# A change to a kernel

A Trainium2 kernel in raw Bass. Each change is traced through the code before it is run; then its result is given, and at the end why.

## The inputs

The reference program's inputs, by name, type and shape:

~~~text
x: float32 [8, 512, 256]
cond_256: float32 [8, 64]
cond_64: float32 [8, 64]
L0_cond_input_basis: float32 [64, 256]
L0_cond_mode_to_rank: float32 [64, 64]
L0_cond_output_basis: float32 [64, 256]
L0_ffn_router_w: float32 [256, 8]
L0_ffn_w1: float32 [8, 256, 512]
L0_ffn_w2: float32 [8, 512, 256]
L1_cond_q_right: float32 [4, 64]
L1_cond_spectral_gate: float32 [1, 1, 1, 64]
L1_ffn_wqkv: float32 [2, 256, 1536]
L1_ffn_q_scale: float32 [2, 64]
L1_ffn_k_scale: float32 [2, 64]
L1_ffn_wo: float32 [2, 512, 256]
L1_ffn_ln_g: float32 [2, 256]
L1_ffn_ln_b: float32 [2, 256]
L1_ffn_w1: float32 [2, 256, 1364]
L1_ffn_b1: float32 [2, 1364]
L1_ffn_w2: float32 [2, 682, 256]
L1_ffn_b2: float32 [2, 256]
~~~

## The kernel

This version passes the check below. Parts that the changes do not touch are left out, as marked.

~~~python
from contextlib import ExitStack
import concourse.bass as bass
from concourse import mybir
from concourse.alu_op_type import AluOpType as ALU
import numpy as np
F32 = mybir.dt.float32
BF16 = mybir.dt.bfloat16
U32 = mybir.dt.uint32
ACT = mybir.ActivationFunctionType
AX = mybir.AxisListType
P = 128
B, T, D = 8, 512, 256
DC = D // P
NW = T // P
K = 64
# ... lines 16 to 24 left out
N_MADE = 19
L = 2
H, DH = 8, 64
# ... lines 28 to 33 left out
LN_EPS = 1e-5
# ... lines 35 to 48 left out
        def st(kind, g=None, w=w):
# ... lines 50 to 61 left out
        return dict(kind=kind, s=s, l=l, **kw)
# ... lines 63 to 87 left out
USES = dict(qkv=3, turn=2, turn_o=1, wo=1, mean=1, var=1, gate=1, value=1, down=1, load=DC, rotate=DC, out=2)
def number(steps, c):
    out = []
    for st in steps:
        st = dict(st)
        kind, s = st["kind"], st["s"]
        st["use"] = c.take("use", USES.get(kind, 0))
        if kind in ("qkv", "rope", "norm", "turn", "turn_o"):
            st["win"] = c.take("win_" + kind, 1)
        if kind in ("score", "turn_p", "pv"):
# ... lines 98 to 103 left out
        for what in ("qkv", "turn", "turn_o", "wo", "gate", "value", "load"):
            st[what + "_use"] = c.n.get("last_" + what)
        st["x_use"] = c.n.get(f"last_x{s}")
        if kind in USES:
            c.n["last_" + kind] = st["use"] + USES[kind] - 1
        if kind in ("rotate", "down"):
# ... lines 110 to 112 left out
def schedule():
# ... lines 114 to 126 left out
    for what in ("turn", "turn_o"):
        assert c.n["last_" + what] - start["last_" + what] == per["use"]
    last = number(front([]) + section((1, 1), None, ffn_steps(0, 1) + out_steps(0))
                  + [x for x in ffn_steps(1, 1) if x] + out_steps(1), Counter(start))
    return first, body, last, per
def build(nc, x, cond_256, cond_64, L0_cond_input_basis, L0_cond_mode_to_rank, L0_cond_output_basis,
# ... lines 133 to 135 left out
    first, body, last, per = schedule()
# ... lines 137 to 139 left out
    assert per["pick"] == LOADS
    assert USE % NP == 0 and WIN % 4 == 0 and GRP % 4 == 0
    ITER = B // 2
    slots_x = nc.dram_tensor("slots_x", [SLOTS, XW], F32, kind="Internal").ap()
    slots_y = nc.dram_tensor("slots_y", [TILES * P, D], F32, kind="Internal").ap()
    SY = slots_y.rearrange("(t p) d -> t p d", p=P)
    x1 = nc.dram_tensor("x_after_moe", [B, P, NW, D], F32, kind="Internal").ap()
    with ExitStack() as whole:
# ... lines 148 to 151 left out
        sb, _, sem = scope(whole)
        ident = sb("ident", [P, P])
        mean_w = sb("mean_w", [P, P])
        ident_bf = sb("ident_bf", [P, P], BF16)
        mask = sb("mask", [P, 2, 2, 2 * P], BF16)
        tabs = sb("tabs", [P, L, 4, NW, DH])
        rot = sb("rot", [P, DC, D])
        wqkv = sb("wqkv", [P, L, DC, 3 * INNER])
        wo = sb("wo", [P, L, IC, D])
        w1 = sb("w1", [P, L, DC, 2 * HID])
        w2 = sb("w2", [P, L, NJ, D])
        lng = sb("lng", [P, L, DC])
        b1 = sb("b1", [P, L, 2, NJ])
        b2 = sb("b2", [P, L, DC])
        consts = sb("consts", [P, 4])
# ... lines 167 to 169 left out
        x1tok = sb("x1tok", [P, NW, D])
# ... lines 171 to 176 left out
        w2m = sb_e("w2m", [P, E, FC, D])
        tile_row = sb_e("tile_row", [1, TILES], U32)
        tile_expert = sb_e("tile_expert", [1, TILES], U32)
        with ExitStack() as st:
            sb, ps, sem = scope(st)
            rw = sb("rw", [P, DC, E])
            lnb = sb("lnb", [P, L, DC])
            b1raw = sb("b1raw", [P, L, 2, NJ])
            basis = sb("basis", [K, D])
# ... lines 186 to 188 left out
            outb = sb("outb", [K, D + E])
            outbT = sb("outbT", [P, DC, K])
            c256 = sb("c256", [P, B])
# ... lines 192 to 198 left out
            pace = sb("pace", [P, 10])
            prod = sb("prod", [K, K])
            srow = sb("srow", [K, 1])
            qr = sb("qr", [P, 4])
            nql = sb("nql", [P, 4])
            nqr = sb("nqr", [P, 4])
# ... lines 205 to 211 stand in the diff
            cterm = sb("cterm", [P, 4, 4])
            rtab = sb("rtab", [P, 4, NW, DH])
            sc = sb("sc", [P, L, 4, DH])
            iota_i = sb("iota_i", [P, E + 1], mybir.dt.int32)
            region_i = sb("region_i", [P, E + 1], mybir.dt.int32)
            lim_i = sb("lim_i", [P, T * B // P], mybir.dt.int32)
# ... lines 218 to 222 left out
            earlier = sb("earlier", [P, P], BF16)
            ones = sb("ones", [P, P])
            ones_bf = sb("ones_bf", [P, P], BF16)
            zero = sb("zero", [P, XW])
            xin = [sb(f"xin{i}", [P, NW, D]) for i in range(2)]
# ... lines 228 to 230 left out
            xo = [sb(f"xo{i}", [P, 2, NW, XW]) for i in range(2)]
            lg = sb("lg", [P, NW, E])
            m8 = sb("m8", [P, NW, 8])
            i8 = sb("i8", [P, NW, 8], U32)
            i8f = sb("i8f", [P, NW, 2])
            gap = sb("gap", [P, NW])
            eg = sb("eg", [P, NW])
            den = sb("den", [P, NW])
# ... lines 239 to 258 left out
            xb = ps("xb", [P, NW, 512])
            tb = [ps(f"tb{i}", [P, 512]) for i in range(2)]
            pb = ps("pb", [P, 512])
            rk = ps("rk", [P, 512])
            lnb_b = xb[:, 0, :]
            basis_in = sem("basis_in")
            ffn_w1_in = sem("ffn_w1_in")
            small_in = sem("small_in")
# ... lines 267 to 272 stand in the diff
            x_copied = sem("x_copied")
            proj_full = sem("proj_full_r")
            projT_done = sem("projT_done")
            hid_full = sem("hid_full")
            hidT_done = sem("hidT_done")
            hits_ready = sem("hits_ready")
# ... lines 279 to 284 left out
            passed = sem("passed")
            totals = sem("totals")
            pads_ready = sem("pads_ready")
            padded = sem("padded")
            lnb_full = sem("lnb_full")
            chain = sem("chain")
# ... lines 291 to 297 stand in the diff
                    n = [0]
                    def small_load(dst, src, eng=sp):
                        eng.dma_start(dst, src, allow_slow_non_contiguous=True).then_inc(small_in, 16)
                        n[0] += 1
                    sp.dma_start(raw[:, :], L0_cond_mode_to_rank).then_inc(basis_in, 16)
                    sp.dma_start(basis[:, :], L0_cond_input_basis).then_inc(basis_in, 16)
                    sp.dma_start(outb[:, 0:D], L0_cond_output_basis).then_inc(basis_in, 16)
                    for half in range(2):
                        small_load(c256[half * K:(half + 1) * K, :], cond_256.rearrange("b k -> k b"))
                        small_load(qr[half * K:(half + 1) * K, :], L1_cond_q_right.rearrange("q k -> k q"))
                        small_load(gate[half * K:(half + 1) * K, :],
# ... lines 309 to 311 left out
                    small_load(rtab[:, :, :, :], rotary.rearrange("k (w p) d -> p k w d", p=P))
                    for l in range(L):
                        for kind, src in ((0, L1_ffn_q_scale), (2, L1_ffn_k_scale)):
                            small_load(sc[:, l, kind, :], src[l].partition_broadcast(P))
                            small_load(sc[:, l, kind + 1, 0:DH // 2],
                                       src[l, DH // 2:DH].partition_broadcast(P))
                            small_load(sc[:, l, kind + 1, DH // 2:DH],
                                       src[l, 0:DH // 2].partition_broadcast(P))
# ... lines 320 to 322 left out
                    assert n[0] == N_SMALL, n[0]
                    for par in range(2):
                        sp.dma_start(xin[par][:, :, :], XROW[par]).then_inc(x_in[par], 16)
                    for l in range(L):
# ... lines 327 to 333 left out
                    for l in range(L):
# ... lines 335 to 352 left out
                    sp.wait_ge(layer_weights, 16 * 4 * L)
                @block.gpsimd
                def _(pool):
                    pool.memset(ident[:, :], 0.0).then_inc(made, 1)
                    pool.memset(ones[:, :], 1.0).then_inc(made, 1)
                    pool.memset(below[:, :], 0.0).then_inc(made, 1)
                    pool.memset(mask[:, :, :, :], 0.0).then_inc(made, 1)
                    pool.memset(earlier[:, :], 1.0).then_inc(made, 1)
                    pool.memset(ones_bf[:, :], 1.0).then_inc(made, 1)
                    pool.memset(zero[:, :], 0.0).then_inc(made, 1)
                    pool.iota(iota_i[:, :], [[1, E + 1]], base=0, channel_multiplier=0).then_inc(made, 1)
                    pool.iota(region_i[:, :], [[REGION, E + 1]], base=0, channel_multiplier=0).then_inc(made, 1)
                    pool.iota(lim_i[:, :], [[P, T * B // P]], base=0, channel_multiplier=0).then_inc(made, 1)
                    pool.iota(off_i[:, :], [[P, TILES]], base=0, channel_multiplier=0).then_inc(made, 1)
                    pool.iota(spare_idx[:, :], [[P, SPARE]], base=E * REGION, channel_multiplier=1).then_inc(made, 1)
                    pool.wait_ge(made, 12)
                    pool.affine_select(out=earlier[:, :], in_=earlier[:, :], compare_op=ALU.is_gt, fill=0.0,
                                       base=0, pattern=[[1, P]], channel_multiplier=-1).then_inc(made, 1)
                    pool.affine_select(out=ident[:, :], in_=ident[:, :], compare_op=ALU.not_equal, fill=1.0,
                                       base=0, pattern=[[-1, P]], channel_multiplier=1).then_inc(made, 1)
                    pool.affine_select(out=below[:, :], in_=below[:, :], compare_op=ALU.is_ge, fill=-1.0,
                                       base=0, pattern=[[1, K]], channel_multiplier=-1).then_inc(made, 1)
                    for par in range(2):
                        cur = mask[:, par, :, par * P:(par + 1) * P]
                        prev = mask[:, par, :, (1 - par) * P:(2 - par) * P]
                        pool.affine_select(out=cur, in_=cur, compare_op=ALU.is_ge, fill=MASKED, base=0,
                                           pattern=[[0, 2], [-1, P]], channel_multiplier=1).then_inc(made, 1)
                        pool.affine_select(out=prev, in_=prev, compare_op=ALU.is_ge, fill=MASKED, base=0,
                                           pattern=[[0, 2], [1, P]], channel_multiplier=-1).then_inc(made, 1)
                    def scatter(n, par):
                        pool.wait_ge(slot_ready, n + 2)
                        pool.wait_ge(xo_copied, n + 2)
                        pool.wait_ge(passed, n + 1)
                        pool.tensor_tensor(pace[:, 8:9], pace[:, 6:7], pace[:, 7:8], ALU.add).then_inc(passed, 1)
                        for k in range(2):
                            for w in range(NW):
                                g = k * NW + w
# ... lines 390 to 395 stand in the diff
                            in_=zero[:, :], in_offset=None).then_inc(scattered[n % 2], 16)
                    pool.wait_ge(v_prep, 3)
                    with pool.Fori(0, B // 2) as i:
                        for par in range(2):
                            scatter(i * 2 + par, par)
                    for s in scattered:
                        pool.wait_ge(s, 16 * G * (B // 2) + 16 * SPARE // 2)
                @block.tensor
                def _(pe):
                    pe.wait_ge(basis_in, 16 * 3)
                    pe.wait_ge(made, N_MADE)
# ... lines 407 to 411 left out
                    done(pe.transpose(pb[0:K, 0:K], raw[:, :], ident[0:K, 0:K]))
                    for c in range(DC):
                        pe.transpose(tb[0][:, c * K:(c + 1) * K], outb[:, c * P:(c + 1) * P], ident[0:K, 0:K])
                    for c in range(DC):
                        mm = pe.transpose(tb[1][:, c * K:(c + 1) * K], basis[:, c * P:(c + 1) * P], ident[0:K, 0:K])
                    done(mm)
                    assert n[0] == 3
                    def turn_x(par, n):
                        pe.wait_ge(x_in[par], n * 16 + 16)
                        for c in range(DC):
                            for w in range(NW):
                                mm = pe.transpose(tb[c][:, w * P:(w + 1) * P], xin[par][:, w, c * P:(c + 1) * P],
                                                  ident[:, :])
                            mm.then_inc(x_full, 1)
                    shifts_of = [(l, side, j) for l in range(L) for side in range(2) for j in range(NJ)]
# ... lines 427 to 432 left out
                    for k in range(K):
                        pe.wait_ge(v_prep, 3 + 3 * k)
                        pe.matmul(rk[0:K, k:K + k + 1], ident[0:K, k:k + 1].to_broadcast([K, K]), aug[:, k:K + k + 1],
# ... lines 436 to 438 left out
                        if k == K // 2 - 1:
                            pe.wait_ge(small_in, 16 * N_SMALL)
                            pe.wait_ge(ffn_w1_in, 16 * L)
# ... lines 442 to 446 left out
                    pe.wait_ge(v_prep, base)
                    pe.transpose(rk[0:K, 0:K], aug[:, K:2 * K], ident[0:K, 0:K]).then_inc(pe_prep, 1)
                    pe.wait_ge(v_prep, base + 1)
                    pe.matmul(pb[0:K, 0:K], rawT[:, :], UT[:, :], start=True, stop=True).then_inc(pe_prep, 1)
                    pe.wait_ge(v_prep, base + 3)
                    pe.matmul(rk[0:K, 0:1], prod[:, :], ones[0:K, 0:1], start=True, stop=True).then_inc(pe_prep, 1)
                    pe.wait_ge(small_in, 16 * N_SMALL)
# ... lines 454 to 456 left out
                    def rank(b):
# ... lines 458 to 461 left out
                        pe.matmul(out_, ones_bf[:, :], hits_before[:, :].unsqueeze(1).to_broadcast([P, G, E]),
# ... lines 463 to 468 left out
                    def sequence(i, par, last):
# ... lines 470 to 474 left out
                        if not last:
# ... lines 476 to 481 left out
                        for w in range(NW):
                            mm = pe.matmul(xb[:, w, 0:D + E], hidT[:, w * P:(w + 1) * P], outb[:, :],
                                           start=True, stop=True)
                        mm.then_inc(xo_full, 1)
                    pe.wait_ge(v_prep, base + 11)
# ... lines 487 to 496 left out
                def _(v):
                    n = [0]
                    def step(ins):
                        n[0] += 1
                        ins.then_inc(v_prep, 1)
                        v.wait_ge(v_prep, n[0])
                    v.wait_ge(made, N_MADE)
# ... lines 504 to 507 left out
                    v.tensor_copy(aug[:, K:2 * K], ident[0:K, 0:K])
                    step(v.tensor_scalar(prod[:, :], ident[0:K, 0:K], 1e-4, None, ALU.mult))
                    step(v.tensor_tensor(aug[:, 0:K], rk[0:K, 0:K], prod[:, :], ALU.add))
                    v.memset(mtr[:, K:P], 0.0)
                    for k, (s, n_) in enumerate(((xo_copied, 1), (passed, 1))):
                        v.memset(pace[:, k:k + 1], 0.0).then_inc(s, n_)
# ... lines 514 to 517 left out
                    step(v.memset(small[:, :], 0.0))
                    for k in range(K):
                        step(v.tensor_scalar(small[:, 1:2], aug[:, k:k + 1], below[:, k:k + 1], None, ALU.mult))
# ... lines 521 to 523 left out
                        step(v.tensor_scalar(row[:, live], rk[0:K, live], small[:, 1:2], None, ALU.mult))
                        step(v.scalar_tensor_tensor(aug[:, live], row[:, live], small[:, 0:1], aug[:, live],
                                                    ALU.mult, ALU.add))
                    v.wait_ge(lnb_full, 1)
                    v.wait_ge(small_b, 16 * 4 * L)
                    full_j = NJ - 1
                    pmv = lnb_b[:, 0:2 * L * NJ].rearrange("p (l s j) -> p l s j", l=L, s=2)
                    v.tensor_tensor(b1[:, :, :, 0:full_j], pmv[:, :, :, 0:full_j], b1raw[:, :, :, 0:full_j], ALU.add)
                    v.tensor_tensor(b1[0:HJ[-1], :, :, full_j:NJ], pmv[0:HJ[-1], :, :, full_j:NJ],
                                    b1raw[0:HJ[-1], :, :, full_j:NJ], ALU.add)
                    v.wait_ge(pe_prep, 3 + K + 1)
                    step(v.tensor_copy(UT[:, :], rk[0:K, 0:K]))
                    v.wait_ge(pe_prep, 3 + K + 2)
                    step(v.tensor_copy(mtr[:, 0:K], pb[0:K, 0:K]))
# ... lines 538 to 544 stand in the diff
                    v.wait_ge(pe_prep, 3 + K + 3)
                    step(v.tensor_scalar(small[:, 7:8], rk[0:K, 0:1], 0.0, 2.0, ALU.is_ge, ALU.mult))
                    step(v.tensor_scalar(small[:, 8:9], small[:, 7:8], -1.0, small[:, 6:7], ALU.add, ALU.mult))
                    step(v.tensor_scalar(srow[:, :], small[:, 8:9], small[:, 4:5], None, ALU.mult))
                    v.wait_ge(pe_prep, 3 + K + 4)
                    step(v.tensor_copy(outb[:, D:D + E], pb[0:K, 0:E]))
                    v.tensor_copy(iota8[:, 0:E], iota_i[:, 0:E])
                    for dst, src in ((region, region_i), (limit, lim_i),
                                     (offset, off_i)):
                        v.tensor_copy(dst[:, :], src[:, :])
# ... lines 555 to 557 left out
                    def link(b, ins):
                        m[0] += 1
                        ins.then_inc(chain, 1)
                        v.wait_ge(chain, b * CH + m[0])
                    def place(b, par):
                        v.wait_ge(rank_full, b + 1)
                        mine = hits[:, bass.ds(b, 1), :, :].rearrange("p o g e -> p (o g) e")
                        link(b, v.tensor_tensor(cand[:, :, :], rk[:, 0:G * E].rearrange("p (g e) -> p g e", g=G),
                                                region[:, 0:E].unsqueeze(1).to_broadcast([P, G, E]), ALU.add))
                        v.tensor_tensor(cand[:, :, :], cand[:, :, :], mine, ALU.mult)
                        link(b, v.tensor_reduce(hit_sum[:, :], mine.rearrange("p g e -> p e g"), AX.X, ALU.add))
                        link(b, v.tensor_reduce(slot_now[:, :], cand[:, :, :], AX.X, ALU.add))
                        v.tensor_tensor(hits_before[:, :], hits_before[:, :], hit_sum[:, :], ALU.add)
                        v.tensor_copy(slot[:, bass.ds(b, 1), :].rearrange("p o g -> p (o g)"), slot_now[:, :])
                        v.tensor_copy(idx[1 - par][:, :], slot_now[:, :]).then_inc(slot_ready, 1)
                    with v.Fori(0, B // 2) as i:
                        for par in range(2):
# ... lines 575 to 577 left out
                            v.tensor_scalar(projT[:, :], pb[0:K, :], c256[0:K, bass.ds(b, 1)], None, ALU.mult
# ... lines 579 to 584 left out
                            v.tensor_copy(lg[:, :, :], xb[:, :, D:D + E]).then_inc(lg_taken, 1)
                            v.wait_ge(lg_taken, b + 1)
                            v.memset(pace[:, 9:10], 0.0)
                            for w in range(NW):
                                last = v.max(m8[:, w, :], lg[:, w, :])
                            link(b, last)
                            v.tensor_tensor(gap[:, :], m8[:, :, 1], m8[:, :, 0], ALU.subtract).then_inc(gap_done, 1)
                            for w in range(NW):
                                last = v.max_index(i8[:, w, :], m8[:, w, :], lg[:, w, :])
                            link(b, last)
                            link(b, v.tensor_copy(i8f[:, :, :], i8[:, :, 0:2]))
                            for k in range(2):
                                last = v.tensor_tensor(
                                    hits[:, bass.ds(b + 1, 1), k * NW:(k + 1) * NW, :].rearrange("p o g e -> p (o g) e"),
                                    iota8[:, 0:E].unsqueeze(1).to_broadcast([P, NW, E]),
                                    i8f[:, :, k:k + 1].to_broadcast([P, NW, E]), ALU.is_equal)
                            last.then_inc(hits_ready, 1)
                            v.wait_ge(exp_done, b + 1)
                            link(b, v.tensor_scalar(den[:, :], eg[:, :], 1.0, 2.0, ALU.add, ALU.mult))
                            link(b, v.reciprocal(den[:, :], den[:, :]))
                            v.wait_ge(scattered[par], i * 16 * G + 16 * SPARE // 2)
                            v.tensor_copy(xo[par][:, 0, :, D], den[:, :])
                            link(b, v.tensor_tensor(xo[par][:, 1, :, D], eg[:, :], den[:, :], ALU.mult))
                            v.wait_ge(xo_copied, b + 2)
                            v.tensor_copy(xo[par][:, 1, :, 0:D], xo[par][:, 0, :, 0:D])
                            assert m[0] == CH, m[0]
# ... lines 611 to 614 left out
                    v.tensor_tensor(pad_start[:, :], count[0:1, :], region[0:1, 0:E], ALU.add).then_inc(pads_ready, 1)
                    link(B, v.tensor_tensor(over[:, :, :], count[:, :].unsqueeze(2).to_broadcast([P, E, T * B // P]),
                                            limit[:, :].unsqueeze(1).to_broadcast([P, E, T * B // P]), ALU.is_gt))
                    link(B, v.tensor_reduce(tiles[:, 0:E], over[:, :, :], AX.X, ALU.add))
                    link(B, v.tensor_copy(end[:, 0:1], tiles[:, 0:1]))
                    for e in range(1, E):
                        link(B, v.tensor_tensor(end[:, e:e + 1], end[:, e - 1:e], tiles[:, e:e + 1], ALU.add))
                    v.memset(begin[:, 0:1], 0.0)
                    link(B, v.tensor_copy(begin[:, 1:E + 1], end[:, 0:E]))
                    link(B, v.tensor_scalar(end[:, :], begin[:, :], float(P), None, ALU.mult))
                    link(B, v.tensor_tensor(shift[:, :], region[:, :], end[:, :], ALU.subtract))
                    tt_ = [1, TILES, E + 1]
                    link(B, v.tensor_tensor(tile_a[:, :, :], offset[0:1, :].unsqueeze(2).to_broadcast(tt_),
                                            end[0:1, :].unsqueeze(1).to_broadcast(tt_), ALU.is_ge))
                    link(B, v.tensor_tensor(tile_b[:, :, 0:E], tile_a[:, :, 0:E], tile_a[:, :, 1:E + 1], ALU.subtract))
                    link(B, v.tensor_copy(tile_b[:, :, E:E + 1], tile_a[:, :, E:E + 1]))
                    link(B, v.tensor_tensor(tile_a[:, :, :], tile_b[:, :, :],
                                            iota8[0:1, :].unsqueeze(1).to_broadcast(tt_), ALU.mult))
                    link(B, v.tensor_reduce(tile_f[:, :], tile_a[:, :, :], AX.X, ALU.add))
                    link(B, v.tensor_copy(tile_expert[:, :], tile_f[:, :]))
                    link(B, v.tensor_tensor(tile_a[:, :, :], tile_b[:, :, :],
                                            shift[0:1, :].unsqueeze(1).to_broadcast(tt_), ALU.mult))
                    link(B, v.tensor_reduce(tile_f[:, :], tile_a[:, :, :], AX.X, ALU.add))
                    v.tensor_tensor(tile_row[:, :], tile_f[:, :], offset[0:1, :], ALU.add)
                    link(B, v.tensor_tensor(
                        cand_all[:, :, :], hits[:, 1:B + 1, :, :].rearrange("p b g e -> p (b g) e"),
                        shift[:, 0:E].unsqueeze(1).to_broadcast([P, B * G, E]), ALU.mult))
# ... lines 642 to 697 stand in the diff
                        for side in range(2):
                            f = side * HID
                            full_j = (NJ - 1) * P
                            a.dma_start(b1raw[:, l, side, 0:NJ - 1],
                                        L1_ffn_b1[l, f:f + full_j].rearrange("(j p) -> p j", p=P),
                                        allow_slow_non_contiguous=True).then_inc(small_b, 16)
# ... lines 704 to 711 left out
                    def sequence(i, par, last):
                        b = i * 2 + par
                        if not last:
                            copy_x(b + 1)
                        a.wait_ge(lg_taken, b + 1)
                        a.wait_ge(scattered[par], i * 16 * G + 16 * SPARE // 2)
# ... lines 718 to 738 stand in the diff
            xt = [sb(f"xt{i}", [P, XW]) for i in range(NB)]
            xs = [sb(f"xs{i}", [P, DC, P]) for i in range(2)]
            tanh = [sb(f"tanh{i}", [P, F]) for i in range(2)]
            hp = [sb(f"hp{i}", [P, F]) for i in range(2)]
            hT = [sb(f"hT{i}", [P, FC, P]) for i in range(2)]
            yt = [sb(f"yt{i}", [P, D]) for i in range(NB)]
# ... lines 745 to 766 left out
            with nc.Block() as block:
                @block.sync
                def _(sp):
# ... lines 770 to 776 left out
                    def one(t, k, i, left):
                        sp.wait_ge(y_copied, t + 3)
                        sp.dma_start(SY[t], yt[k][:, :]).then_inc(y_stored[k], 16)
                        if left > NB:
# ... lines 781 to 785 left out
                def _(pe):
                    def turn_x(t, k, n):
                        pe.wait_ge(tile_in[k], n * 16 + 16)
                        for c in range(DC):
                            mm = pe.transpose(xb[k % 2][:, c, :], xt[k][:, c * P:(c + 1) * P], ident[:, :])
# ... lines 791 to 800 left out
                    def one(t, k, i, left):
                        if left > 2:
                            turn_x(t + 2, (k + 2) % NB, i + (k + 2) // NB)
                        pe.wait_ge(hp_ready, t + 1)
                        for j in range(FC):
                            mm = pe.transpose(tb[k % 2][:, j, :], hp[k % 2][:, j * P:(j + 1) * P], ident[:, :])
                        mm.then_inc(t_full, 1)
                        if left > 1:
# ... lines 809 to 814 left out
                        for j in range(FC):
                            mm = pe.matmul(yb[k % 2][:, 0:D], hT[k % 2][:, j, :],
# ... lines 817 to 825 left out
                def _(v):
# ... lines 827 to 829 left out
                    def silu(t, k):
                        v.wait_ge(tanh_done, t + 1)
                        v.scalar_tensor_tensor(hp[k % 2][:, :], tanh[k % 2][:, :], 1.0, ub[k % 2][:, :],
                                               ALU.add, ALU.mult).then_inc(hp_ready, 1)
                    def one(t, k, i, left):
                        if left > 1:
# ... lines 836 to 838 left out
                        v.tensor_scalar(yt[k][:, :], yb[k % 2][:, 0:D], xt[k][:, D:D + 1], None, ALU.mult
# ... lines 840 to 843 left out
                def _(a):
# ... lines 845 to 848 left out
                    def act(t, k):
                        a.wait_ge(u_full, t + 1)
                        a.activation(tanh[k % 2][:, :], ub[k % 2][:, :], ACT.Tanh, scale=0.5).then_inc(tanh_done, 1)
                    def one(t, k, i, left):
                        if left > 2:
# ... lines 854 to 856 left out
                        if left > 1:
# ... lines 858 to 863 left out
        with ExitStack() as st:
# ... lines 865 to 874 left out
            ss = sb("ssum", [P, 2 * H])
# ... lines 876 to 888 left out
            on = sb("on", [P, INNER])
# ... lines 890 to 898 left out
            sc = [ps(f"sc{i}", [P, 2, 2 * P]) for i in range(2)]
# ... lines 900 to 957 left out
            with nc.Block() as block:
                @block.sync
                def _(sp):
# ... lines 961 to 964 left out
                    def one(st, i, last_out=False, fetch_first=False):
                        if st["kind"] == "pick" and st["k"] == TOP - 1:
                            n = i * 2 + st["pick"]
                            sp.wait_ge(picked[TOP - 1], at(st["pick"], i, LOADS, 16 * NW, 16 * NW))
# ... lines 969 to 1130 left out
                def _(a):
                    a.preload_act_table_set("natural_log_exp_and_others")
                    def one(st, i):
                        kind, s, u = st["kind"], st["s"], st["use"]
                        l, w = st.get("l"), st.get("w")
                        if kind in ("load", "rotate"):
                            for c in range(DC):
                                o = wait_full(a, u + c, i)
                                dst = x1T[:, c, :] if kind == "load" else xT[s][:, c, 1:T + 1]
                                a.copy(dst, o[:, :]).then_inc(proj_taken[(u + c) % NP], 1)
                        elif kind == "qkv":
                            wait(a, parts_ready, at(st["win"], i, WIN, 2, -2))
                            for k in range(3):
# ... lines 1144 to 1146 left out
                                dst = raw[:, st["win"] % 2, k, :] if k < 2 else vv[:, st["win"] % 4, :]
                                a.copy(dst, o[:, :]).then_inc(proj_taken[(u + k) % NP], 1)
                        elif kind == "norm":
                            win = st["win"]
                            a.wait_ge(floored, at(win, i, WIN, 1, 1))
                            a.activation(lns[:, :], ss[:, :], ACT.Ln, scale=LN_SHIFT).then_inc(logged, 1)
# ... lines 1153 to 1155 left out
                        elif kind == "turn":
                            wait(a, s_full, at(st["win"], i, WIN, 4))
                            for k in range(2):
                                o = wait_full(a, u + k, i)
                                dst = kT[:, :, st["win"] % 2, :] if k else qT[:, :, :]
                                a.copy(dst, o[:, :].rearrange("p (c t) -> p c t", c=IC)
                                       ).then_inc(proj_taken[(u + k) % NP], 1)
                        elif kind == "score":
# ... lines 1164 to 1167 left out
                            for hh in range(2):
                                head = head_of(st["g"], hh)
                                ins = a.activation(prob[:, g % 4, hh, 0:n], sc[g % 2][:, hh, 0:n], ACT.Exp,
                                                   bias=nm[:, g % 4, hh:hh + 1],
                                                   accum_out=rs[:, st["win"] % 2, head:head + 1])
                            ins.then_inc(exp_done, 1)
# ... lines 1174 to 1183 left out
                        elif kind == "var":
                            o = wait_full(a, u, i)
                            a.activation(lnv[:, :], o[:, :], ACT.Ln, bias=consts[:, 0:1]).then_inc(proj_taken[u % NP], 1)
                            wait_taken(a, u, i)
                            a.activation(rstd[:, :], lnv[:, :], ACT.Exp, scale=-0.5).then_inc(rstd_ready, 1)
# ... lines 1189 to 1201 left out
                def _(pool):
                    for s in range(2):
                        ins = pool.memset(xT[s][:, :, 0:1], 0.0)
                    ins.then_inc(edge, 1)
# ... lines 1206 to 1208 left out
                    def one(st, i):
                        kind = st["kind"]
                        if kind == "pick":
                            n, k = st["pick"], st["k"]
                            if k == 0:
                                pool.wait_ge(loaded, at(n, i, LOADS, 16, 16))
                                pool.tensor_tensor(rows[:, :], y_row[:, bass.ds(i * LOADS + n, 1), :].rearrange(
                                    "p o g -> p (o g)"), no_rows[:, :], ALU.add).then_inc(rows_ready, 1)
                                pool.wait_ge(rows_ready, at(n, i, LOADS, 1, 1))
                            else:
                                pool.wait_ge(picked[k - 1], at(n, i, LOADS, 16 * NW, 16 * NW))
                            pool.wait_ge(passed, at(n, i, LOADS, 2, k + 1))
                            pool.tensor_tensor(pace[:, 0:1], pace[:, 1:2], pace[:, 1:2], ALU.add).then_inc(passed, 1)
                            for w in range(NW):
                                g = k * NW + w
                                pool.indirect_dma_start(
                                    out=x1tok[:, w, :], out_offset=None, in_=slots_y,
                                    in_offset=bass.IndirectOffsetOnAxis(ap=rows[:, g:g + 1], axis=0),
                                    compute_op=ALU.add).then_inc(picked[k], 16)
# ... lines 1228 to 1254 left out
                def _(v):
                    v.memset(outt[:, :, :], 0.0).then_inc(saved, 16)
                    def one(st, i):
                        kind, s, u = st["kind"], st["s"], st["use"]
                        l, w = st.get("l"), st.get("w")
                        if kind == "rope":
                            win = st["win"]
                            wait(v, rope_done, at(win, i, WIN, 2))
                            for k in range(2):
# ... lines 1264 to 1268 left out
                                for half in range(2):
                                    d0, s0 = half * DH // 2, (1 - half) * DH // 2
                                    t = tabs[:, l, 2 * k + 1, w, d0:d0 + DH // 2].unsqueeze(1).to_broadcast([P, H, DH // 2])
                                    ins = v.tensor_tensor(sw[:, :, d0:d0 + DH // 2], src[:, :, s0:s0 + DH // 2], t,
                                                          ALU.mult)
                                ins.then_inc(parts_ready, 1)
                        elif kind == "norm":
# ... lines 1276 to 1280 left out
                            v.tensor_scalar(ss[:, :], ss[:, :], NORM_FLOOR, None, ALU.max).then_inc(floored, 1)
# ... lines 1282 to 1299 left out
                        elif kind == "wo":
                            o = wait_full(v, u, i)
                            x_ = xT[s][:, st["c"], 1:T + 1]
                            v.tensor_tensor(x_, o[:, :], x_, ALU.add).then_inc(proj_taken[u % NP], 1)
                        elif kind == "mean":
                            o = wait_full(v, u, i)
                            for c in range(DC):
                                ins = v.tensor_tensor(xc[:, c, :], xs(s, c), o[:, :], ALU.subtract)
                            ins.then_inc(proj_taken[u % NP], 1)
# ... lines 1309 to 1313 left out
                        elif kind == "value":
# ... lines 1315 to 1318 left out
                            v.scalar_tensor_tensor(hid[0:HJ[j], j, :], o[0:HJ[j], :], b1[0:HJ[j], l, 0, j:j + 1],
                                                   gb[0:HJ[j], j, :], ALU.add, ALU.mult).then_inc(proj_taken[u % NP], 1)
# ... lines 1321 to 1334 left out
def rotary_tables():
    f = np.float32
    half = np.arange(0, DH, 2, dtype=f)
# ... lines 1338 to 1343 left out
    scale = np.power(base[None, :], power[:, None]).astype(f)
    scale = np.concatenate([scale, scale], axis=-1)
# ... lines 1346 to 1368 left out
~~~

## The check

Each version is built for the chip and then run in the instruction-level simulator with its race detector on. The run must end, and the outputs must be finite and agree with the reference within bounds. A version can fail by a data race, a semaphore race, a deadlock, NaN or inf, wrong values, a read of memory that it has not written, or a refusal by the build. The simulator fills memory that was never written with NaN and refuses most reads of bytes that still belong to an earlier tile.

## Change 1, to the kernel above

~~~diff
--- before.py
+++ after.py
@@ -205,7 +205,7 @@
             ql = sb("ql", [P, 4])
             gate = sb("gate", [P, 1])
             ss = sb("ss", [P, 8])
-            sq8 = sb("sq8", [P, B])
+            sq8 = sb("sq8", [P, 2, B])
             Lm = sb("Lm", [P, 4, 4])
             Rm = sb("Rm", [P, 4, 4])
             coef = sb("coef", [P, 4, 4])
@@ -267,6 +267,7 @@
             made = sem("made")
             pe_prep = sem("pe_prep")
             v_prep = sem("v_prep")
+            p_prep = sem("p_prep")
             a_prep = sem("a_prep")
             x_in = [sem(f"x_in{i}") for i in range(2)]
             x_full = sem("x_full")
@@ -291,7 +292,7 @@
             exp_done = sem("exp_done_a")
             gap_done = sem("gap_done")
             N_SMALL = 24
-            PREP_QN = 3 + 3 * K + 16
+            PREP_QN = 5
             with nc.Block() as block:
                 @block.sync
                 def _(sp):
@@ -390,6 +391,67 @@
                                 pool.indirect_dma_start(
                                     out=slots_x, out_offset=bass.IndirectOffsetOnAxis(ap=idx[par][:, g:g + 1], axis=0),
                                     in_=xo[par][:, k, w, :], in_offset=None).then_inc(scattered[par], 16)
+                    n = [0]
+                    def pool_step(ins):
+                        n[0] += 1
+                        ins.then_inc(p_prep, 1)
+                        pool.wait_ge(p_prep, n[0])
+                    pool.wait_ge(small_in, 16 * N_SMALL)
+                    pool.wait_ge(made, N_MADE)
+                    pool.tensor_scalar(mean_w[:, :], ones[:, :], 1.0 / D, None, ALU.mult)
+                    pool.tensor_copy(ident_bf[:, :], ident[:, :])
+                    for k, val in enumerate((LN_EPS, 10 * float(np.log(2.0)), 1e-8, 0.0)):
+                        pool.memset(consts[:, k:k + 1], val)
+                    pool.tensor_tensor(sq8[:, 0, :], c256[:, :], c256[:, :], ALU.mult)
+                    pool.memset(sq8[:, 1, 4:8], 0.0)
+                    pool_step(pool.tensor_tensor(sq8[:, 1, 0:4], qr[:, :], qr[:, :], ALU.mult))
+                    for n_ in (4, 2):
+                        pool_step(pool.tensor_tensor(sq8[:, :, 0:n_], sq8[:, :, 0:n_], sq8[:, :, n_:2 * n_], ALU.add))
+                    pool_step(pool.tensor_tensor(ss[:, 0:2], sq8[:, :, 0], sq8[:, :, 1], ALU.add))
+                    pool_step(pool.tensor_scalar(ss[:, 0:2], ss[:, 0:2], 1e-8, None, ALU.add))
+                    QN = n[0]
+                    pool.wait_ge(a_prep, 2)
+                    pool_step(pool.tensor_tensor(ss[:, 4:6], ss[:, 2:4], ss[:, 2:4], ALU.mult))
+                    pool_step(pool.tensor_tensor(ss[:, 4:6], ss[:, 4:6], ss[:, 0:2], ALU.mult))
+                    pool_step(pool.tensor_scalar(ss[:, 4:6], ss[:, 4:6], -0.5, 1.5, ALU.mult, ALU.add))
+                    pool_step(pool.tensor_tensor(ss[:, 6:8], ss[:, 4:6], ss[:, 2:4], ALU.mult))
+                    pool_step(pool.tensor_scalar(ql[:, :], c256[:, 0:4], ss[:, 6:7], None, ALU.mult))
+                    pool_step(pool.tensor_scalar(qr[:, :], qr[:, :], ss[:, 7:8], gate[:, 0:1], ALU.mult, ALU.mult))
+                    pool_step(pool.tensor_scalar(nql[:, :], ql[:, :], -1.0, None, ALU.mult))
+                    pool_step(pool.tensor_scalar(nqr[:, :], qr[:, :], -1.0, None, ALU.mult))
+                    W_, X_, Y_, Z_ = 0, 1, 2, 3
+                    left = [[(1, W_), (-1, X_), (-1, Y_), (-1, Z_)], [(1, X_), (1, W_), (-1, Z_), (1, Y_)],
+                            [(1, Y_), (1, Z_), (1, W_), (-1, X_)], [(1, Z_), (-1, Y_), (1, X_), (1, W_)]]
+                    right = [[(1, W_), (-1, X_), (-1, Y_), (-1, Z_)], [(1, X_), (1, W_), (1, Z_), (-1, Y_)],
+                             [(1, Y_), (-1, Z_), (1, W_), (1, X_)], [(1, Z_), (1, Y_), (-1, X_), (1, W_)]]
+                    for o in range(4):
+                        for m in range(4):
+                            s_, q_ = left[o][m]
+                            pool.tensor_copy(Lm[:, m, o:o + 1], (ql if s_ > 0 else nql)[:, q_:q_ + 1])
+                            s_, q_ = right[o][m]
+                            s_ = s_ if q_ == W_ else -s_
+                            last = pool.tensor_copy(Rm[:, o, m:m + 1], (qr if s_ > 0 else nqr)[:, q_:q_ + 1])
+                    pool_step(last)
+                    for m in range(4):
+                        dst = coef if m == 0 else cterm
+                        pool_step(pool.tensor_tensor(dst[:, :, :], Lm[:, m, :].unsqueeze(2).to_broadcast([P, 4, 4]),
+                                             Rm[:, m, :].unsqueeze(1).to_broadcast([P, 4, 4]), ALU.mult))
+                        if m:
+                            pool_step(pool.tensor_tensor(coef[:, :, :], coef[:, :, :], cterm[:, :, :], ALU.add))
+                    for half in range(2):
+                        p0 = half * K
+                        for c in range(DC):
+                            for o in range(4):
+                                last = pool.tensor_scalar(
+                                    rot[p0:p0 + K, c, o * K:(o + 1) * K], ident[p0:p0 + K, p0:p0 + K],
+                                    coef[p0:p0 + K, o, 2 * c + half:2 * c + half + 1], None, ALU.mult)
+                        pool_step(last)
+                    for l in range(L):
+                        for kind in range(4):
+                            last = pool.tensor_tensor(tabs[:, l, kind, :, :], rtab[:, kind, :, :],
+                                                   sc[:, l, kind, :].unsqueeze(1).to_broadcast([P, NW, DH]), ALU.mult)
+                    pool_step(last)
+                    assert QN == PREP_QN, QN
                     for n in range(SPARE):
                         pool.indirect_dma_start(
                             out=slots_x, out_offset=bass.IndirectOffsetOnAxis(ap=spare_idx[:, n:n + 1], axis=0),
@@ -538,7 +600,7 @@
                     step(v.tensor_tensor(prod[:, :], mtr[:, 0:K], raw[:, :], ALU.mult))
                     step(v.tensor_tensor(row[:, 0:K], aug[:, 0:K], ident[0:K, 0:K], ALU.mult))
                     step(v.tensor_reduce(small[:, 2:3], row[:, 0:K], AX.X, ALU.add))
-                    v.wait_ge(a_prep, 2)
+                    v.wait_ge(a_prep, 4)
                     step(v.tensor_scalar(small[:, 5:6], small[:, 4:5], small[:, 4:5], small[:, 2:3],
                                          ALU.mult, ALU.mult))
                     step(v.tensor_scalar(small[:, 6:7], small[:, 5:6], -0.5, 1.5, ALU.mult, ALU.add))
@@ -642,56 +704,6 @@
                     link(B, v.tensor_reduce(shifts[:, :], cand_all[:, :, :], AX.X, ALU.add))
                     v.tensor_tensor(y_row[:, :, :], slot[:, 1:B + 1, :],
                                     shifts[:, :].rearrange("p (b g) -> p b g", b=B), ALU.subtract)
-                    v.tensor_scalar(mean_w[:, :], ones[:, :], 1.0 / D, None, ALU.mult)
-                    v.tensor_copy(ident_bf[:, :], ident[:, :])
-                    for k, val in enumerate((LN_EPS, 10 * float(np.log(2.0)), 1e-8, 0.0)):
-                        v.memset(consts[:, k:k + 1], val)
-                    step(v.tensor_tensor(sq8[:, :], c256[:, :], c256[:, :], ALU.mult))
-                    step(v.tensor_reduce(ss[:, 0:1], sq8[:, :], AX.X, ALU.add))
-                    step(v.tensor_tensor(sq8[:, 0:4], qr[:, :], qr[:, :], ALU.mult))
-                    step(v.tensor_reduce(ss[:, 1:2], sq8[:, 0:4], AX.X, ALU.add))
-                    step(v.tensor_scalar(ss[:, 0:2], ss[:, 0:2], 1e-8, None, ALU.add))
-                    QN = n[0]
-                    v.wait_ge(a_prep, 4)
-                    step(v.tensor_tensor(ss[:, 4:6], ss[:, 2:4], ss[:, 2:4], ALU.mult))
-                    step(v.tensor_tensor(ss[:, 4:6], ss[:, 4:6], ss[:, 0:2], ALU.mult))
-                    step(v.tensor_scalar(ss[:, 4:6], ss[:, 4:6], -0.5, 1.5, ALU.mult, ALU.add))
-                    step(v.tensor_tensor(ss[:, 6:8], ss[:, 4:6], ss[:, 2:4], ALU.mult))
-                    step(v.tensor_scalar(ql[:, :], c256[:, 0:4], ss[:, 6:7], None, ALU.mult))
-                    step(v.tensor_scalar(qr[:, :], qr[:, :], ss[:, 7:8], gate[:, 0:1], ALU.mult, ALU.mult))
-                    step(v.tensor_scalar(nql[:, :], ql[:, :], -1.0, None, ALU.mult))
-                    step(v.tensor_scalar(nqr[:, :], qr[:, :], -1.0, None, ALU.mult))
-                    W_, X_, Y_, Z_ = 0, 1, 2, 3
-                    left = [[(1, W_), (-1, X_), (-1, Y_), (-1, Z_)], [(1, X_), (1, W_), (-1, Z_), (1, Y_)],
-                            [(1, Y_), (1, Z_), (1, W_), (-1, X_)], [(1, Z_), (-1, Y_), (1, X_), (1, W_)]]
-                    right = [[(1, W_), (-1, X_), (-1, Y_), (-1, Z_)], [(1, X_), (1, W_), (1, Z_), (-1, Y_)],
-                             [(1, Y_), (-1, Z_), (1, W_), (1, X_)], [(1, Z_), (1, Y_), (-1, X_), (1, W_)]]
-                    for o in range(4):
-                        for m in range(4):
-                            s_, q_ = left[o][m]
-                            v.tensor_copy(Lm[:, m, o:o + 1], (ql if s_ > 0 else nql)[:, q_:q_ + 1])
-                            s_, q_ = right[o][m]
-                            s_ = s_ if q_ == W_ else -s_
-                            last = v.tensor_copy(Rm[:, o, m:m + 1], (qr if s_ > 0 else nqr)[:, q_:q_ + 1])
-                    step(last)
-                    for m in range(4):
-                        dst = coef if m == 0 else cterm
-                        step(v.tensor_tensor(dst[:, :, :], Lm[:, m, :].unsqueeze(2).to_broadcast([P, 4, 4]),
-                                             Rm[:, m, :].unsqueeze(1).to_broadcast([P, 4, 4]), ALU.mult))
-                        if m:
-                            step(v.tensor_tensor(coef[:, :, :], coef[:, :, :], cterm[:, :, :], ALU.add))
-                    for c in range(DC):
-                        for half in range(2):
-                            p0 = half * K
-                            for o in range(4):
-                                v.tensor_scalar(rot[p0:p0 + K, c, o * K:(o + 1) * K], ident[p0:p0 + K, p0:p0 + K],
-                                                coef[p0:p0 + K, o, 2 * c + half:2 * c + half + 1], None, ALU.mult)
-                    for l in range(L):
-                        for kind in range(4):
-                            last = v.tensor_tensor(tabs[:, l, kind, :, :], rtab[:, kind, :, :],
-                                                   sc[:, l, kind, :].unsqueeze(1).to_broadcast([P, NW, DH]), ALU.mult)
-                    step(last)
-                    assert QN == PREP_QN, QN
                 @block.scalar
                 def _(a):
                     for l in range(L):
@@ -718,21 +730,21 @@
                         a.copy(xo[par][:, 0, :, 0:D], xb[:, :, 0:D]).then_inc(xo_copied, 1)
                         a.wait_ge(gap_done, b + 1)
                         a.activation(eg[:, :], gap[:, :], ACT.Exp).then_inc(exp_done, 1)
+                    a.wait_ge(p_prep, PREP_QN)
+                    a.activation(ss[:, 2:4], ss[:, 0:2], ACT.Ln).then_inc(a_prep, 1)
+                    a.wait_ge(a_prep, 1)
+                    a.activation(ss[:, 2:4], ss[:, 2:4], ACT.Exp, scale=-0.5).then_inc(a_prep, 1)
                     copy_x(0)
                     base = 3 + 3 * K
                     a.wait_ge(v_prep, base + 5)
                     a.activation(small[:, 3:4], small[:, 2:3], ACT.Ln).then_inc(a_prep, 1)
-                    a.wait_ge(a_prep, 1)
+                    a.wait_ge(a_prep, 3)
                     a.activation(small[:, 4:5], small[:, 3:4], ACT.Exp, scale=-0.5).then_inc(a_prep, 1)
                     with a.Fori(0, B // 2 - 1) as i:
                         for par in range(2):
                             sequence(i, par, False)
                     sequence(B // 2 - 1, 0, False)
                     sequence(B // 2 - 1, 1, True)
-                    a.wait_ge(v_prep, PREP_QN)
-                    a.activation(ss[:, 2:4], ss[:, 0:2], ACT.Ln).then_inc(a_prep, 1)
-                    a.wait_ge(a_prep, 3)
-                    a.activation(ss[:, 2:4], ss[:, 2:4], ACT.Exp, scale=-0.5).then_inc(a_prep, 1)
         with ExitStack() as st:
             sb, ps, sem = scope(st)
             NB = 6
~~~

### Trace

1. The diff, hunk by hunk.
 - `sq8` goes from `[P, B]` to `[P, 2, B]` F32, which adds 32 bytes per partition.
 - A new semaphore `p_prep` appears.
 - `PREP_QN` goes from `3 + 3 * K + 16` to 5.
 - The Pool queue gains a block between the definition of `scatter` and the spare scatters. It touches `mean_w`, `ident_bf`, `consts`, `sq8`, `ss`, `ql`, `qr`, `nql`, `nqr`, `Lm`, `Rm`, `coef`, `cterm`, `rot` and `tabs`.
 - The Vector wait on `a_prep` goes from 2 to 4.
 - The Vector queue loses the same preparation at its tail.
 - On the Scalar queue the Ln/Exp pair on `ss` moves from the end to before `copy_x(0)`, and its partner on `small` now waits `a_prep` 3.

2. Counts on `p_prep`. The steps before `QN = n[0]` are the `qr` square (1), the add with `n_` = 4 (2), the add with `n_` = 2 (3), the sum into `ss[:, 0:2]` (4) and the 1e-8 add (5). So QN = 5 and `assert QN == PREP_QN` holds. Scalar's `a.wait_ge(p_prep, PREP_QN)` therefore opens after the 1e-8 add. Only Pool increments `p_prep`, and each step waits for its own value, so no other increment can meet that wait.

3. Counts on `a_prep`. Scalar issues Ln on `ss` (1), waits 1, Exp on `ss` (2), later Ln on `small` (3), waits 3, Exp on `small` (4). Pool's `wait_ge(a_prep, 2)` needs the `ss` Exp, and Vector's `wait_ge(a_prep, 4)` needs the `small` Exp. All four increments come from one strict FIFO queue, so values 2 and 4 each have one meaning. The renumbering is consistent on all three engines.

4. Does the wait graph close into a cycle? Pool waits for `small_in` 384 and `made` 19. Its own queue supplies `made`: 12 memsets and iotas, 3 selects, 4 mask selects, total 19, all issued earlier. `small_in` comes from loads at the head of the sync queue. Pool reaches 5, Scalar answers with 2, Pool goes on. Before its wait Scalar shows DMA starts only. Scalar then does `copy_x(0)` and waits `v_prep` base + 5. Vector reaches that through PE, with no need of Pool beyond `made`. Pool's spare scatters follow the block unconditionally. No cycle is found.

5. `v_prep` numbering after the removal. With base = 3 + 3K, `UT` is +1, `mtr` +2, `prod` +3, `row` +4 and the reduce into `small[:, 2:3]` +5, as before. The old tail held steps from base + 12 on, and only the old Scalar wait named base + 16. The remaining waits of the other engines (`v_prep` 3, 3 + 3 * k for each k, base, base + 1, base + 3, base + 5, base + 11) all name steps that stay.

6. The `sq8` arithmetic. Row 0 gets eight squares of `c256`; row 1 gets four squares of `qr` in 0:4 and zeros in 4:8. With `n_` = 4, columns 0:4 gain 4:8; with `n_` = 2, columns 0:2 gain 2:4; then columns 0 and 1 are added. `ss[:, 0]` is the sum over 8 and `ss[:, 1]` the sum over 4, as the old reductions gave. The output overlaps only the identical first input, never the second: 0:4 against 4:8, and 0:2 against 2:4. All 16 columns are written before they are read.

7. Do the two unincremented instructions (the `c256` square and the zero memset) land before the first add? The add waits for `p_prep` 1 from the `qr` square. The Trainium skill's GPSIMD page warns that consecutive Pool instructions are no barrier between Q7 cores, but each core runs its own share in order, and completion needs all eight. Hence the `qr` square's completion implies the two before it on every core. Every operand here also stays on its own partitions. The suspicion closes on `pool.wait_ge(p_prep, n[0])`.

8. The dependent chain. `ss[:, 4:6]` is stepped three times, then `ss[:, 6:8]`, `ql`, `qr`, `nql`, `nqr`, each with a wait. The 32 copies into `Lm` and `Rm` read only finished tensors, and the last one is stepped. For m = 0 `coef` is written; for m = 1, 2, 3 `cterm` is written, waited, and added into `coef` with a wait, so no `cterm` is overwritten while being read. `rot` half 0 uses partitions 0 to 63 and half 1 uses 64 to 127, with `ident`, `coef` and output on the same range. Per half, 2 × 4 blocks of 64 columns fill `rot[:, 0:2, 0:256]`. `tabs` gets all 2 × 4 slices. The last step is waited.

9. Legality for Pool. Every operand named is an SBUF `sb` tensor; none is `rk`, `pb`, `xb` or `tb`, so the ban on PSUM does not apply. The two pointer scalars `ss[:, 7:8]` and `gate[:, 0:1]` are both F32. The bf16 cast in `tensor_copy` is elementwise. As to names, `n` is a list until `for n in range(SPARE)` rebinds it, and `pool_step` is not called after that; `scatter` has its own parameter `n`.

10. Shared reads. `c256`, `ident`, `ones`, `rtab` and `sc` are read by Pool while others may read them; no printed line writes them after their waits. `qr` is rewritten in place by Pool, and its old Vector reader is removed. `mean_w`, `ident_bf`, `consts`, `rot` and `tabs` were formerly written at Vector's tail, so the passing code had no reader of their results within this block that could now come too early.

11. The lost tail wait on Vector. Formerly `step(last)` followed the `y_row` write and waited for the queue. Now `y_row` is Vector's last printed instruction, and it carries no increment. Could the next scope's loads into `xt` overwrite `shifts` or `slot` while it still reads them? If they shared bytes, that would rest on the end of `nc.Block()`. The Trainium skill does not say what that exit does. Pool's new writes themselves end in a wait; the later Pool read of `y_row` also rests on the end of `nc.Block()`. No printed line shows the exit leaving an engine undrained.

12. Weighing. Counts, shapes and waits agree, and the numerical change is only the order of addition. The riskiest new access is Pool's read of `ss[:, 2:4]` written by Scalar, closed by `pool.wait_ge(a_prep, 2)`. The residual doubt is the uncovered `y_row` instruction at block exit, a possible race rather than a certain one. The forecast is a pass.

Verdict before the run: it passes the check (chance of passing: 82 in 100).

### Result

The version passed the check.

## Why change 1 passed

A near version failed with a data race:

~~~text
RaceCondition: Serialization hazard (Pool instruction with Q7 core 0 reading SBUF partitions 64-79 then Pool instruction with Q7 core 4 reading SBUF partitions 64-79): the earlier instruction is Pool instruction #100 and engine Pool is only synchronized with Pool instructions through #84 when the current instruction issues; two Q7 cores both reading, or both writing, the same 16 SBUF partitions at the same time can corrupt data and hang the Pool engine (seen on trn2 hardware). Make the Pool engine wait for the earlier instruction's completion before it issues the current one.
Earlier instruction:
[cut]
~~~

From that version to this one:

~~~diff
--- before.py
+++ after.py
@@ -439,10 +439,12 @@
                         if m:
                             pool_step(pool.tensor_tensor(coef[:, :, :], coef[:, :, :], cterm[:, :, :], ALU.add))
-                    for c in range(DC):
-                        for half in range(2):
-                            p0 = half * K
+                    for half in range(2):
+                        p0 = half * K
+                        for c in range(DC):
                             for o in range(4):
-                                pool.tensor_scalar(rot[p0:p0 + K, c, o * K:(o + 1) * K], ident[p0:p0 + K, p0:p0 + K],
-                                                coef[p0:p0 + K, o, 2 * c + half:2 * c + half + 1], None, ALU.mult)
+                                last = pool.tensor_scalar(
+                                    rot[p0:p0 + K, c, o * K:(o + 1) * K], ident[p0:p0 + K, p0:p0 + K],
+                                    coef[p0:p0 + K, o, 2 * c + half:2 * c + half + 1], None, ALU.mult)
+                        pool_step(last)
                     for l in range(L):
                         for kind in range(4):
~~~

The easiest place to break is the move of `rot` to Pool. Its second half starts at partition 64 (`p0 = half * K`, K = 64), and Q7 cores are counted from the operand's start partition, so core 0 reads partitions 64 to 79 there. The next Pool compute instruction writes `tabs` from operands that start at partition 0 and span 128, so core 4 reads the same 64 to 79.

The deciding rule comes from the message: two Q7 cores must not read, or write, the same 16 partitions at the same time. Pool must wait for the earlier instruction first. The GPSIMD page adds only that consecutive Pool instructions are no barrier between cores.

`pool_step(last)` at the end of the `half` loop supplies that wait before `tabs`. The near version had no wait in those loops. Its message says Pool was synchronized through #84 and blames #100: 16 instructions, which fits the 2 × 2 × 4 `rot` writes after the last stepped `coef` add. The pair is likely the last `rot` write and the first `tabs` write; the message does not name them.

The wait after half 0 is not needed for this pair: half 0 has cores 0 to 3 on partitions 0 to 63, as `tabs` does. Dropping it alone was not run. The old code did this work on Vector, which has no Q7 cores.

The trace in hindsight. The waits and counts of steps 2 to 8 carried the forecast, but none closed the risk that the near version met.

Step 12 is false: "The riskiest new access is Pool's read of `ss[:, 2:4]` written by Scalar". The near version broke at `rot` followed by `tabs`, and the line that protects it is `pool_step(last)` inside the `half` loop. Step 8 cleared `rot` by matching ranges and did not ask which cores serve partitions 64 to 127.

Step 11 rested on a guess about what leaving the block does; the pass shows no race there in the simulator, and says nothing of the chip. Step 4 leaned partly on left-out lines.

To carry over. When work on part of the partitions is moved to Pool, check every neighbouring Pool instruction whose operands start at another partition: cores are counted from the operand's start, so the same 16 partitions can fall to two cores, and where both read, or both write, them, a completion wait or an explicit drain must stand between the two instructions.
